# A change to a kernel

A Trainium2 kernel in raw Bass. Each change is traced through the code before it is run; then its result is given, and at the end why.

## The inputs

From the reference program:

~~~python
kernel_name = 'mk_sandwich_d1_jaxref_r8_95e8ee'
~~~

The reference program's inputs, by name, type and shape:

~~~text
L0_attn_hidden_size: float32 [4, 512, 512]
L0_attn_Wq_c: float32 [192, 512]
L0_attn_bq_c: float32 [192]
L0_attn_Wq_up: float32 [6144, 192]
L0_attn_bq_up: float32 [6144]
L0_attn_Wkv_c: float32 [128, 512]
L0_attn_bkv_c: float32 [128]
L0_attn_Wkv_up: float32 [8192, 64]
L0_attn_bkv_up: float32 [8192]
L0_attn_Wo: float32 [512, 128]
L0_attn_bo: float32 [512]
L0_ffn_w1: float32 [1376, 512]
L0_ffn_w2: float32 [1376, 512]
L0_ffn_w3: float32 [512, 1376]
~~~

## The kernel

This version passes the check below. Parts that the changes do not touch are left out, as marked.

~~~python
from contextlib import ExitStack
import numpy as np
import concourse.bass as bass
from concourse import mybir
F32 = mybir.dt.float32
F32R = mybir.dt.float32r
ALU = mybir.AluOpType
ACT = mybir.ActivationFunctionType
AX_X = mybir.AxisListType.X
P = 128
B, S, H = 4, 512, 512
TOK = B * S
NT = TOK // P
TB = S // P
HT = H // P
NH = 32
QL, C, ROPE, NOPE, VD = 192, 64, 64, 128, 128
PAIRS = NH // 2
NP = B * PAIRS
SCALE = 1.0 / float(np.sqrt(NOPE + ROPE))
EPS = 1e-5
F = 1376
FT = (F + P - 1) // P
FK = [P] * (FT - 1) + [F - (FT - 1) * P]
FP = FT * P
BLK = 64
W1_AT, W2_AT, W3_AT = 0, FT * H, 2 * FT * H
W3_Q = 4
CH = 256
NCH = -(-(W3_AT + W3_Q * F) // CH)
QCOLS = NCH * CH
LEAD = NCH - NP
assert LEAD == 2
# ... lines 34 to 38 left out
STEPS = [float(v) for v in _NF4[1:] - _NF4[:-1]]
LEVELS = len(BOUNDS)
# ... lines 41 to 47 stand in the diff
        engine.wait_ge(semaphore, value)
def layout(nc):
    m = {}
    def put(at, items):
        for name, shape, dt in items:
            size = 4 * int(np.prod(shape[1:]))
            m[name] = nc.alloc_sbuf_tensor_at(name, shape, dt, offset=at)
            at += (size + 31) // 32 * 32
        assert at <= SBUF_END, (items[-1][0], at)
        return at
    shared = put(SBUF_AT, [
        ("ident", [P, P], F32), ("osum", [P, TOK], F32), ("bv_sum", [P, 1], F32),
# ... lines 60 to 72 left out
    put(quant, [
# ... lines 74 to 76 left out
        ("ctx", [P, 2, S], F32),
        ("inv_sum", [P, 2, S], F32),
        ("negmax", [P, 8], F32), ("rowsum", [P, 2, 8], F32), ("rinv", [P, 2, 8], F32),
    ])
    put(kept, [
        ("x_all", [P, NT, H], F32), ("x_norm", [P, TB, H], F32),
        ("xt_hi", [P, HT, S], F32R), ("xt_lo", [P, HT, S], F32R), ("kv_f", [P, S], F32),
        ("wkv_hi", [P, HT, P], F32R), ("wkv_lo", [P, HT, P], F32R), ("bqc", [P, 2], F32), ("bkvc", [P, 1], F32),
        ("wn_in", [P, HP, 2, 2 * P], F32), ("wk_in", [P, HP, 2, C], F32), ("wr_in", [P, HP, 2, 2, ROPE], F32),
        ("bqn", [P, NH], F32), ("bqr", [P, NH], F32), ("bv", [P, NH], F32),
        ("st1", [P, TB, 6], F32), ("mv1", [P, TB, 2], F32), ("sd1", [P, TB], F32), ("rs1", [P, TB], F32), ("eps1", [P, 1], F32), ("fence1", [P, 1], F32),
# ... lines 88 to 109 stand in the diff
                 woT, bo, w_ffn, ident, out):
    with ExitStack() as ctx:
        m = layout(nc)
        banks = ctx.enter_context(nc.psum_tensor("banks", [P, 8, 512], F32))
        inv_row = nc.dram_tensor("inv_row", (2, 2, P, TB), F32, kind="Internal").ap()
        c_rows = nc.dram_tensor("c_rows", (P, B, TB, C), F32, kind="Internal").ap()
        dq = nc.dram_tensor("dq", (P, QCOLS), F32, kind="Internal").ap()
        def sem(name):
# ... lines 118 to 123 stand in the diff
        ident_in, consts_in, wkv_in, wq_in, x_in = (sem(n) for n in ("ident_in", "consts_in", "wkv_in", "wq_in", "x_in"))
        x0_in = [sem(f"x0_in{t}") for t in range(TB)]
        wsplit_hi, wsplit = sem("wsplit_hi"), sem("wsplit")
        ln_stat, ln_var, ln_std, ln_rcp, ln_done = (sem(n) for n in ("ln_stat", "ln_var", "ln_std", "ln_rcp", "ln_done"))
        xt_psum, xt_hi_done, xt_split = sem("xt_psum"), sem("xt_hi_done"), sem("xt_split")
        proj_psum, proj_hi, proj_split = sem("proj_psum"), sem("proj_hi"), sem("proj_split")
        kvf_done, ct_psum, c_done, c_stored = (sem(n) for n in ("kvf_done", "ct_psum", "c_done", "c_stored"))
        head_in = [sem(f"head_in{i}") for i in range(HP)]
        mh_psum, mh_hi, mh_split = sem("mh_psum"), sem("mh_hi"), sem("mh_split")
        bvs_done, dve_consts, rope_bias = sem("bvs_done"), sem("dve_consts"), sem("rope_bias")
        chunk_in, chunk_out = ([sem(f"{n}{u}") for u in range(2)] for n in ("chunk_in", "chunk_out"))
        scaled, below_done, above_done, pos_done, pool_step, chunk_done = (
            sem(n) for n in ("scaled", "below_done", "above_done", "pos_done", "pool_step", "chunk_done"))
        m_loaded, c_loaded, wv_loaded = (
            [sem(f"{n}{u}") for u in range(2)] for n in ("m_loaded", "c_loaded", "wv_loaded"))
        q_psum, q_hi, q_split = sem("q_psum"), sem("q_hi"), sem("q_split")
        score_psum, max_done, exp_done, rcp_done = (
            sem(n) for n in ("score_psum", "max_done", "exp_done", "rcp_done"))
# ... lines 142 to 151 stand in the diff
        x1t_psum, x1t_hi_done, x1t_split = sem("x1t_psum"), sem("x1t_hi_done"), sem("x1t_split")
        gate_psum, up_psum, silu_done, hid_done, h_hi_done, h_split = (
            sem(n) for n in ("gate_psum", "up_psum", "silu_done", "hid_done", "h_hi_done", "h_split"))
        down_psum, out_read, out_done, stored = sem("down_psum"), sem("out_read"), sem("out_done"), sem("stored")
        blk = ctx.enter_context(nc.Block())
        @blk.sync
        def _(sp):
            for t in range(TB):
                sp.dma_start(m["x_all"][:, t, :], x_tiles[t]).then_inc(x0_in[t], 16)
            sp.dma_start(m["ident"][:, :], ident).then_inc(ident_in, 16)
# ... lines 162 to 171 left out
            for b in range(1, B):
# ... lines 173 to 176 left out
                sp.dma_start(m["x_all"][:, TB * b:TB * (b + 1), :], x_batch[:, b, :, :]).then_inc(x_in, 16)
# ... lines 178 to 186 left out
            def load_m(n, u, first=False):
# ... lines 188 to 190 left out
                sp.dma_start(m["m_now"][:, u, :, :, :, :].bitcast(F32),
                             m["m_all"][:, bass.ds(2 * g, 2), :, :, :].bitcast(F32)).then_inc(m_loaded[u], 16)
                sp.dma_start(m["bias_now"][:, u, :], m["q_bias"][:, bass.ds(2 * g, 2)]).then_inc(m_loaded[u], 16)
            def load_c(n, u, first=False):
                if not first:
                    sp.wait_ge(ctx_psum, n - 1)
                sp.dma_start(m["c_now"][:, u, :, :], c_rows[:, bass.ds(n // PAIRS, 1), :, :]).then_inc(c_loaded[u], 16)
            def load_wv(n, u, first=False):
                if not first:
                    sp.wait_ge(o_psum, n - 1)
                sp.dma_start(m["wv_now"][:, u, :], wv_upT[:, bass.ds((n % PAIRS) * VD, VD)]).then_inc(wv_loaded[u], 16)
# ... lines 202 to 207 left out
            sp.wait_ge(c_done, B)
# ... lines 209 to 217 left out
            def load_inv(n, u):
                sp.wait_ge(inv_stored[u], 8 * (n - u) + 16)
                for s in range(2):
                    sp.dma_start(m["inv_sum"][s * C:(s + 1) * C, u, :],
# ... lines 222 to 228 stand in the diff
                load_c(n, u, first)
                if begun:
                    load_inv(n - 1, 1 - u)
                if begun:
                    store_chunk(n + LEAD - 1, 1 - u)
# ... lines 234 to 239 stand in the diff
                for u in range(2):
# ... lines 241 to 272 stand in the diff
                sp.wait_ge(stored, 16 * (b + 1))
                if b + 2 < B:
                    load_x1(b + 2)
        @blk.tensor
        def _(pe):
            def three(o, lhs, rhs, first=True, last=True):
                pe.matmul(o, lhs[0], rhs[1], start=first, stop=False)
                pe.matmul(o, lhs[1], rhs[0], start=False, stop=False)
                return pe.matmul(o, lhs[0], rhs[0], start=False, stop=last)
# ... lines 282 to 333 left out
            def queries(n, s, u):
                j = 2 * n + s
                if s == 0:
                    pe.wait_ge(m_loaded[u], 16 * (n - u) + 32)
                if not (isinstance(j, int) and j == 0):
                    pe.wait_ge(q_split, j)
# ... lines 340 to 354 left out
            def attend(n, u, j):
                if j == 0:
                    pe.wait_ge(probt_done, 8 * n + 8)
                    pe.wait_ge(c_loaded[u], 8 * (n - u) + 16)
                    after(pe, o_added, n)
# ... lines 360 to 363 left out
                    last.then_inc(ctx_psum, 1)
            def values(n, u):
# ... lines 366 to 371 stand in the diff
                    k = 8 * n + tau
                    if t == 0:
                        pe.wait_ge(q_split, 2 * n + s + 1)
                    if not (isinstance(k, int) and k < 4):
                        pe.wait_ge(exp_done, k - 3)
                    tok = bass.ds((n // PAIRS) * S, S)
                    three(bank(t), (m["qe_hi"][:, s, t * P:(t + 1) * P], m["qe_lo"][:, s, t * P:(t + 1) * P]),
# ... lines 379 to 386 left out
                        values(n - 2, u)
                    if tau == 4 and not last:
# ... lines 389 to 394 stand in the diff
                prelude(b)
            prelude(B - 1, last=True)
            pe.wait_ge(proj_split, 3 * B)
            pe.wait_ge(c_done, B)
            step(0, 0, first=True)
            step(1, 1)
            with pe.Fori(1, NP // 2 - 1) as i:
                for u in range(2):
                    step(2 * i + u, u)
            step(NP - 2, 0)
            step(NP - 1, 1, last=True)
# ... lines 406 to 423 stand in the diff
                    pe.wait_ge(x1t_split, TB * b + t - 1)
                for k in range(HT):
# ... lines 426 to 459 stand in the diff
                    after(pe, out_read, TB * b)
                rows = FK[i]
                for t in range(TB):
                    last = three(bank(4 + t), (m["h_hi"][0:rows, i % 2, t * P:(t + 1) * P],
# ... lines 464 to 488 stand in the diff
                return act.activation(o, i, ACT.Identity if "bias" in kw else ACT.Copy, **kw)
            act.dma_start(m["wkv"][:, :, :], wkv_cT).then_inc(wkv_in, 16)
            act.dma_start(m["wq"][:, :, :], wq_cT).then_inc(wq_in, 16)
            def deviation_x(b):
                act.wait_ge(ln_var, b + 1)
                act.activation(m["sd1"][:, :], m["mv1"][:, :, 1], ACT.Sqrt, bias=m["eps1"][:, 0:1]).then_inc(ln_std, 1)
            def turned_x_hi(b, t):
                act.wait_ge(xt_psum, TB * b + t + 1)
                if t == 0:
                    after(act, proj_psum, 3 * b)
                split_hi(m["xt_hi"][:, :, t * P:(t + 1) * P],
                         bank(t % 2).rearrange("p (k q) -> p k q", k=HT)).then_inc(xt_hi_done, 1)
# ... lines 501 to 510 left out
            def projections_hi(b):
                tok = bass.ds(b * S, S)
                for j, (hi, bias) in enumerate(((m["kv_hi"], m["bkvc"][:, 0:1]), (m["qa_hi"], m["bqc"][:, 0:1]),
                                                (m["qb"], m["bqc"][:, 1:2]))):
                    act.wait_ge(proj_psum, 3 * b + j + 1)
                    split_hi(hi[:, tok], bank(2 + j), bias=bias).then_inc(proj_hi, 1)
# ... lines 517 to 533 left out
            split_hi(m["wkv_hi"][:, :, :], m["wkv"][:, :, :]).then_inc(wsplit_hi, 1)
            act.wait_ge(dve_consts, 1)
            deviation_x(0)
            act.wait_ge(wq_in, 16)
            split_hi(m["wq_hi"][:, :, :], m["wq"][:, :, :]).then_inc(wsplit_hi, 1)
# ... lines 539 to 542 left out
            prelude(B - 1, last=True)
            def queries_hi(j, s, u):
# ... lines 545 to 547 left out
                split_hi(m["qe_hi"][:, s, :], bank(6), bias=m["bias_now"][:, u, s:s + 1]).then_inc(q_hi, 1)
            def evacuate(n, tau, u):
                act.wait_ge(probt_psum, 8 * n + tau + 1)
                if tau == 0 and not (isinstance(n, int) and n < 2):
                    act.wait_ge(ctx_psum, n - 1)
# ... lines 553 to 558 stand in the diff
                    if not (first and tau < 4):
                        evacuate(*((n, tau - 4, u) if tau >= 4 else (n - 1, tau + 4, 1 - u)))
# ... lines 561 to 565 left out
                    act.activation(m["prob"][:, tau, :], bank(tau % 4), ACT.Exp, bias=m["negmax"][:, tau:tau + 1],
# ... lines 567 to 572 stand in the diff
            step(0, 0, first=True)
            step(1, 1)
            with act.Fori(1, NP // 2 - 1) as i:
                for u in range(2):
                    step(2 * i + u, u)
            step(NP - 2, 0)
# ... lines 579 to 592 stand in the diff
                act.wait_ge(var, 2 * b + n + 1 if which == "a" else b + 1)
                act.activation(sd[:, :], mv[:, :, 1], ACT.Sqrt, bias=m["eps2"][:, 0:1]).then_inc(std, 1)
            def turned_hi(b, t):
                act.wait_ge(x1t_psum, TB * b + t + 1)
                if t == 0:
# ... lines 598 to 620 stand in the diff
                    if i == 0 and not first:
                        deviation("b", b - 1, 0)
                    act.wait_ge(hid_done, FT * b + i + 1)
# ... lines 624 to 635 stand in the diff
                        turned_hi(b + 1, t)
            batch(0, first=True)
            with act.Fori(1, B - 1) as b:
                batch(b)
            batch(B - 1, last=True)
            deviation("b", B - 1, 0)
        @blk.gpsimd
        def _(pool):
            def blocks(ap):
                return ap.rearrange("p (k e) -> p k e", e=BLK)
            def chunk(n, u):
                for i in range(NEG):
# ... lines 648 to 651 left out
                    pool.tensor_tensor(m["w_neg"][:, :], m["below"][:, i, :],
                                       m["minus1"][:, :] if i == 0 else m["w_neg"][:, :], ALU.add).then_inc(pool_step, 1)
                pool.wait_ge(pos_done, n + 1)
                pool.wait_ge(pool_step, (NEG + 1) * n + NEG)
                pool.tensor_tensor(m["w_neg"][:, :], m["w_neg"][:, :], m["w_pos"][:, u, :], ALU.add).then_inc(pool_step, 1)
                pool.wait_ge(pool_step, (NEG + 1) * n + NEG + 1)
                if not (isinstance(n, int) and n < 2):
                    pool.wait_ge(chunk_out[u], 8 * (n - u))
                pool.tensor_tensor(blocks(m["w_out"][:, u, :]), blocks(m["w_neg"][:, :]),
                                   m["w_max"][:, u, :].unsqueeze(2).to_broadcast((P, CH // BLK, BLK)),
                                   ALU.mult).then_inc(chunk_done, 1)
            pool.wait_ge(dve_consts, 3)
# ... lines 664 to 669 left out
        def _(dve):
            def f32(ap):
                return ap.bitcast(F32)
            def split_lo(o, full, hi):
                return dve.tensor_tensor(o, full, f32(hi), ALU.subtract)
# ... lines 675 to 757 left out
            def projection_lo(b, j):
                lo, hi, bias, r = ((m["kv_lo"], m["kv_hi"], m["bkvc"][:, 0:1], 0),
# ... lines 760 to 798 left out
            dve.memset(m["osum"][:, :], 0.0).then_inc(dve_consts, 1)
            dve.wait_ge(consts_in, 80)
            dve.tensor_reduce(m["bv_sum"][:, :], m["bv"][:, :], AX_X, ALU.add).then_inc(bvs_done, 1)
# ... lines 802 to 805 left out
            def queries_lo(j, s, u):
                dve.wait_ge(q_hi, j + 1)
                dve.scalar_tensor_tensor(out=m["qe_lo"][:, s, :], in0=bank(6), scalar=m["bias_now"][:, u, s:s + 1],
                                         in1=f32(m["qe_hi"][:, s, :]), op0=ALU.add, op1=ALU.subtract).then_inc(q_split, 1)
            def invert(n, u):
                dve.wait_ge(exp_done, 8 * n + 8)
                dve.reciprocal(m["rinv"][:, u, :], m["rowsum"][:, u, :]).then_inc(rcp_done, 1)
            def normalise(n, u):
                dve.wait_ge(ctx_psum, n + 1)
                dve.wait_ge(inv_loaded[u], 16 * (n - u) + 32)
                dve.tensor_tensor(m["ctx"][:, u, :].rearrange("p (t q) -> p t q", t=TB),
                                  bank(7).rearrange("p (t q) -> p t q", t=TB),
                                  m["inv_sum"][:, u, :].rearrange("p (q t) -> p t q", t=TB), ALU.mult).then_inc(ctx_done, 1)
            def add_output(n):
# ... lines 820 to 825 stand in the diff
                c = n + LEAD
                for tau in range(8):
# ... lines 828 to 843 left out
                    if tau == 4 and not (isinstance(n, int) and n < 2):
# ... lines 845 to 850 stand in the diff
            step(0, 0, first=True)
            step(1, 1)
            with dve.Fori(1, NP // 2 - 1) as i:
                for u in range(2):
                    step(2 * i + u, u)
# ... lines 856 to 973 stand in the diff
                    for t in range(TB):
                        turned_lo(b + 1, t)
            batch(0, first=True)
# ... lines 977 to 982 stand in the diff
           L0_attn_bkv_c, L0_attn_Wkv_up, L0_attn_bkv_up, L0_attn_Wo, L0_attn_bo, L0_ffn_w1, L0_ffn_w2, L0_ffn_w3):
# ... lines 984 to 1000 left out
    for at, w in ((W1_AT, arr(L0_ffn_w1)), (W2_AT, arr(L0_ffn_w2))):
# ... lines 1002 to 1004 left out
    w3 = arr(L0_ffn_w3).reshape(2, P, 2 * F).transpose(1, 0, 2)
# ... lines 1006 to 1034 left out
~~~

## The check

Each version is built for the chip and then run in the instruction-level simulator with its race detector on. The run must end, and the outputs must be finite and agree with the reference within bounds. A version can fail by a data race, a semaphore race, a deadlock, NaN or inf, wrong values, a read of memory that it has not written, or a refusal by the build. The simulator fills memory that was never written with NaN and refuses most reads of bytes that still belong to an earlier tile.

## Change 1, to the kernel above

~~~diff
--- before.py
+++ after.py
@@ -41,7 +41,7 @@
 NEG = int(np.argmin(np.abs(_NF4)))
 POS = LEVELS - NEG
 HP = PAIRS // B
-PROJECT_AT, LN_AT, X1_AT, XN_AT = 2, 6, 7, 8
+PROJECT_AT, LN_AT, X1_AT, X1_LN_AT, XN_AT = 1, 5, 6, 7, 8
 SBUF_AT, SBUF_END = 16512, 229344
 def after(engine, semaphore, value):
     if not (isinstance(value, int) and value <= 0):
@@ -88,22 +88,21 @@
         ("wkv", [P, HT, P], F32), ("wq_hi", [P, HT, 2 * P], F32R), ("wq_lo", [P, HT, 2 * P], F32R),
         ("c_nat", [P, B, TB, C], F32),
     ])
-    x1t_at = put(shared, [
-        ("w1_hi", [P, HT, FP], F32R), ("w1_lo", [P, HT, FP], F32R),
-        ("w2_hi", [P, HT, FP], F32R), ("w2_lo", [P, HT, FP], F32R),
-        ("w3_hi", [P, FT, H], F32R), ("w3_lo", [P, FT, H], F32R),
-    ])
-    put(x1t_at, [
-        ("x1t_hi", [P, HT, S], F32R), ("x1t_lo", [P, HT, S], F32R),
-        ("x1", [P, 2, TB, H], F32), ("xn", [P, TB, H], F32), ("tmp", [P, 2, H], F32),
-        ("gate", [P, S], F32), ("hid", [P, S], F32),
-        ("h_hi", [P, 2, S], F32R), ("h_lo", [P, 2, S], F32R),
+    weights_at = put(shared, [
         ("wo", [P, H], F32), ("bo", [P, H], F32), ("o_now", [P, S], F32),
+        ("x1", [P, 2, TB, H], F32), ("xn", [P, TB, H], F32), ("dq_in", [P, 3, H], F32),
         ("st2", [P, TB, 6], F32), ("mv2", [P, TB, 2], F32), ("sd2", [P, TB], F32), ("rs2", [P, TB], F32),
         ("st3", [P, TB, 6], F32), ("mv3", [P, TB, 2], F32), ("sd3", [P, TB], F32), ("rs3", [P, TB], F32),
         ("eps2", [P, 1], F32), ("fence2", [P, 1], F32),
     ])
-    m["dq_in"] = nc.alloc_sbuf_tensor_at("dq_in", [P, 2, 3, H], F32, offset=x1t_at)
+    put(weights_at, [
+        ("w1_hi", [P, HT, FP], F32R), ("w1_lo", [P, HT, FP], F32R),
+        ("w2_hi", [P, HT, FP], F32R), ("w2_lo", [P, HT, FP], F32R),
+        ("w3_hi", [P, FT, H], F32R), ("w3_lo", [P, FT, H], F32R),
+        ("x1t_hi", [P, HT, S], F32R), ("x1t_lo", [P, HT, S], F32R),
+        ("gate", [P, S], F32), ("hid", [P, S], F32),
+        ("h_hi", [P, 2, S], F32R), ("h_lo", [P, 2, S], F32R),
+    ])
     m["wq"] = m["x_all"][:, NT - TB:NT, :].rearrange("p t d -> p (t d)")[:, 0:2 * HT * P].rearrange("p (k c) -> p k c", k=HT)
     return m
 def block_kernel(nc, x, wq_cT, bq_c, wkv_cT, bkv_c, wq_nope, wq_ropeT, bq_nope, bq_rope, wk_up, wv_upT, bv_up,
@@ -118,6 +117,12 @@
             return ctx.enter_context(nc.semaphore(name))
         def bank(k):
             return banks[:, k, :]
+        def weights_bank(w):
+            if w < 2:
+                return bank(2 + w).rearrange("p (k q) -> p k q", k=HT)
+            return bank(2).rearrange("p (t r q) -> p t r q", t=2, r=2)
+        def w3_view(w3, i):
+            return w3[:, i:i + 1, :].rearrange("p a (t q r) -> p (a t) r q", t=2, r=2)
         x_tiles = x.rearrange("(t p) d -> t p d", p=P)
         out_tiles = out.rearrange("(b t p) d -> p b t d", p=P, t=TB)
         x_batch = x.rearrange("(b t p) d -> p b t d", p=P, t=TB)
@@ -142,10 +147,10 @@
         inv_stored, inv_loaded = ([sem(f"{n}{u}") for u in range(2)] for n in ("inv_stored", "inv_loaded"))
         probt_psum, probt_done = sem("probt_psum"), sem("probt_done")
         ctx_psum, ctx_done, o_psum, o_added = sem("ctx_psum"), sem("ctx_done"), sem("o_psum"), sem("o_added")
-        dq_loaded = [sem(f"dq_loaded{u}") for u in range(2)]
+        dq_loaded = sem("dq_loaded")
         wt_psum, wt_hi, wt_split = sem("wt_psum"), sem("wt_hi"), sem("wt_split")
-        ffn_consts, x1_in, o_now_done, y_psum, y_done, fenced = (
-            sem(n) for n in ("ffn_consts", "x1_in", "o_now_done", "y_psum", "y_done", "fenced"))
+        ffn_consts, x1_in, o_now_done, y_psum, y_done = (
+            sem(n) for n in ("ffn_consts", "x1_in", "o_now_done", "y_psum", "y_done"))
         ln_a_stat, ln_a_var, ln_a_std, ln_a_inv, ln_a_norm, x1_done, xn_done = (
             sem(n) for n in ("ln_a_stat", "ln_a_var", "ln_a_std", "ln_a_inv", "ln_a_norm", "x1_done", "xn_done"))
         ln_b_stat, ln_b_var, ln_b_std, ln_b_inv = (sem(n) for n in ("ln_b_stat", "ln_b_var", "ln_b_std", "ln_b_inv"))
@@ -222,7 +227,12 @@
                                  inv_row[u, s].rearrange("p t -> (p t)").partition_broadcast(C)).then_inc(inv_loaded[u], 16)
             def step(n, u, first=False, last=False):
                 begun = not (first and u == 0)
-                if not last:
+                if last:
+                    sp.wait_ge(m_loaded[1], 16 * (NP - 2) + 32)
+                    sp.dma_start(m["wo"][:, :], woT).then_inc(ffn_consts, 16)
+                    sp.dma_start(m["bo"][:, :], bo.partition_broadcast(P)).then_inc(ffn_consts, 16)
+                    load_x1(0)
+                else:
                     load_m(n + 1, 1 - u, not begun)
                 if begun:
                     store_inv(n - 1, 1 - u)
@@ -234,6 +244,15 @@
                     if not last:
                         load_chunk(n + LEAD + 1, 1 - u)
                 load_wv(n, u, first)
+            def load_x1(b):
+                sp.dma_start(m["x1"][:, b % 2, :, :], x_batch[:, b, :, :]).then_inc(x1_in, 16)
+            def load_dq(i):
+                after(sp, wt_psum, 3 * i)
+                for k, at in ((0, W1_AT), (1, W2_AT)):
+                    sp.dma_start(m["dq_in"][:, k, :], dq[:, bass.ds(at + i * H, H)]).then_inc(dq_loaded, 16)
+                for q in range(W3_Q):
+                    sp.dma_start(m["dq_in"][:, 2, q * P:(q + 1) * P],
+                                 dq[:, bass.ds(W3_AT + q * F + i * P, P)]).then_inc(dq_loaded, 16)
             for n in range(2):
                 step(n, n, first=True)
             with sp.Fori(1, NP // 2 - 1) as i:
@@ -241,32 +260,18 @@
                     step(2 * i + u, u)
             step(NP - 2, 0)
             step(NP - 1, 1, last=True)
+            assert W3_AT + (W3_Q - 1) * F + P <= (NCH - 1) * CH
+            sp.wait_ge(chunk_out[0], 8 * (NCH - 2) + 16)
+            sp.wait_ge(chunk_out[1], 8 * (NCH - 4) + 16)
+            load_dq(0)
             store_inv(NP - 1, 1)
             load_inv(NP - 1, 1)
             store_chunk(NCH - 1, 1)
-            for u in range(2):
-                sp.wait_ge(chunk_out[u], 8 * NCH)
-            sp.wait_ge(o_added, NP)
-            sp.dma_start(m["wo"][:, :], woT).then_inc(ffn_consts, 16)
-            sp.dma_start(m["bo"][:, :], bo.partition_broadcast(P)).then_inc(ffn_consts, 16)
-            def load_x1(b):
-                sp.dma_start(m["x1"][:, b % 2, :, :], x_batch[:, b, :, :]).then_inc(x1_in, 16)
-            def load_dq(i, u):
-                after(sp, wt_psum, 3 * i - 3)
-                for k, at in ((0, W1_AT), (1, W2_AT)):
-                    sp.dma_start(m["dq_in"][:, u, k, :], dq[:, bass.ds(at + i * H, H)]).then_inc(dq_loaded[u], 16)
-                for q in range(W3_Q):
-                    sp.dma_start(m["dq_in"][:, u, 2, q * P:(q + 1) * P],
-                                 dq[:, bass.ds(W3_AT + q * F + i * P, P)]).then_inc(dq_loaded[u], 16)
-            load_x1(0)
-            load_dq(0, 0)
-            load_dq(1, 1)
-            with sp.Fori(1, FT // 2) as j:
-                for u in range(2):
-                    load_dq(2 * j + u, u)
-            load_dq(FT - 1, (FT - 1) % 2)
             sp.wait_ge(x1_in, 16)
             load_x1(1)
+            sp.wait_ge(chunk_out[1], 8 * NCH)
+            with sp.Fori(1, FT) as i:
+                load_dq(i)
             for b in range(B):
                 sp.wait_ge(out_done, TB * (b + 1))
                 sp.dma_start(out_tiles[:, b, :, :], m["x1"][:, b % 2, :, :]).then_inc(stored, 16)
@@ -366,6 +371,20 @@
                 pe.wait_ge(ctx_done, n + 1)
                 pe.wait_ge(wv_loaded[u], 8 * (n - u) + 16)
                 pe.matmul(bank(7), m["wv_now"][:, u, :], m["ctx"][:, u, :], start=True, stop=True).then_inc(o_psum, 1)
+            def turn_weights(i, w):
+                if w == 0:
+                    pe.wait_ge(dq_loaded, 96 * i + 96)
+                after(pe, wt_split, (3 * i, 3 * i - 1, 3 * i + 1)[w])
+                for k in range(4):
+                    last = pe.transpose(bank(2 + w % 2)[:, k * P:(k + 1) * P],
+                                        m["dq_in"][:, w, k * P:(k + 1) * P], m["ident"][:, :])
+                last.then_inc(wt_psum, 1)
+            def project(b, t, o):
+                if t == 0:
+                    pe.wait_ge(o_now_done, b + 1)
+                else:
+                    pe.wait_ge(y_done, TB * b + t)
+                pe.matmul(o, m["o_now"][:, t * P:(t + 1) * P], m["wo"][:, :], start=True, stop=True).then_inc(y_psum, 1)
             def step(n, u, first=False, last=False):
                 for tau in range(8):
                     s, t = tau // 4, tau % 4
@@ -389,6 +408,11 @@
                         queries(n + 1, 0, 1 - u)
                     if tau >= 5 and not first:
                         attend(n - 1, 1 - u, tau - 5)
+                    if last and 3 <= tau < 3 + TB:
+                        if tau == 3:
+                            pe.wait_ge(q_split, 2 * NP)
+                            pe.wait_ge(ffn_consts, 32)
+                        project(0, tau - 3, bank(6))
             pe.wait_ge(ident_in, 16)
             prelude(0, first=True)
             with pe.Fori(1, B - 1) as b:
@@ -406,18 +430,13 @@
             for tau in range(4, 8):
                 transposes(8 * (NP - 1) + tau, tau)
             attend(NP - 2, 0, TB - 1)
+            turn_weights(0, 0)
+            turn_weights(0, 1)
             values(NP - 2, 0)
             for j in range(TB):
                 attend(NP - 1, 1, j)
             values(NP - 1, 1)
-            def project(b, t):
-                if t == 0:
-                    pe.wait_ge(o_now_done, b + 1)
-                    after(pe, x1t_split, TB * b)
-                if t >= 2:
-                    pe.wait_ge(y_done, TB * b + t - 1)
-                pe.matmul(bank(2 + t % 2), m["o_now"][:, t * P:(t + 1) * P], m["wo"][:, :],
-                          start=True, stop=True).then_inc(y_psum, 1)
+            turn_weights(0, 2)
             def turn(b, t):
                 pe.wait_ge(xn_done, TB * b + t + 1)
                 if t >= 2:
@@ -426,34 +445,16 @@
                     last = pe.transpose(bank(2 + t % 2)[:, k * P:(k + 1) * P], m["xn"][:, t, k * P:(k + 1) * P],
                                         m["ident"][:, :])
                 last.then_inc(x1t_psum, 1)
-            def turn_weights(i, u):
-                pe.wait_ge(dq_loaded[u], 48 * (i - u) + 96)
-                after(pe, wt_split, 3 * i)
-                for w in range(3):
-                    for k in range(4):
-                        last = pe.transpose(bank(4 + w)[:, k * P:(k + 1) * P],
-                                            m["dq_in"][:, u, w, k * P:(k + 1) * P], m["ident"][:, :])
-                    last.then_inc(wt_psum, 1)
-            pe.wait_ge(ffn_consts, 32)
-            for t in range(TB):
-                project(0, t)
-            turn_weights(0, 0)
-            turn_weights(1, 1)
-            with pe.Fori(1, FT // 2) as j:
-                for u in range(2):
-                    turn_weights(2 * j + u, u)
-            turn_weights(FT - 1, (FT - 1) % 2)
             for t in range(TB):
                 turn(0, t)
-            pe.wait_ge(wt_split, 3 * FT)
-            def up_and_gate(b, i):
-                for at, hi, lo, used, done in ((0, m["w1_hi"], m["w1_lo"], silu_done, gate_psum),
-                                               (1, m["w2_hi"], m["w2_lo"], hid_done, up_psum)):
-                    after(pe, used, FT * b + i)
-                    for k in range(HT):
-                        last = three(bank(at), (hi[:, k, i * P:(i + 1) * P], lo[:, k, i * P:(i + 1) * P]),
-                                     (m["x1t_hi"][:, k, :], m["x1t_lo"][:, k, :]), k == 0, k == HT - 1)
-                    last.then_inc(done, 1)
+            def up_or_gate(b, i, j):
+                hi, lo, used, done = ((m["w1_hi"], m["w1_lo"], silu_done, gate_psum),
+                                      (m["w2_hi"], m["w2_lo"], hid_done, up_psum))[j]
+                after(pe, used, FT * b + i)
+                for k in range(HT):
+                    last = three(bank(j), (hi[:, k, i * P:(i + 1) * P], lo[:, k, i * P:(i + 1) * P]),
+                                 (m["x1t_hi"][:, k, :], m["x1t_lo"][:, k, :]), k == 0, k == HT - 1)
+                last.then_inc(done, 1)
             def down(b, i):
                 pe.wait_ge(h_split, FT * b + i + 1)
                 if i == 0:
@@ -464,25 +465,39 @@
                                                m["h_lo"][0:rows, i % 2, t * P:(t + 1) * P]),
                                  (m["w3_hi"][0:rows, i, :], m["w3_lo"][0:rows, i, :]), i == 0, i == FT - 1)
                 last.then_inc(down_psum, 1)
-            def batch(b, last=False):
+            def batch(b, first=False, last=False):
                 pe.wait_ge(x1t_split, TB * b + TB)
                 for i in range(FT):
-                    up_and_gate(b, i)
+                    if first:
+                        pe.wait_ge(wt_split, 3 * i + 2)
+                    up_or_gate(b, i, 0)
+                    if first and i + 1 < FT:
+                        turn_weights(i + 1, 0)
+                        if 0 <= i - 1 - PROJECT_AT < TB:
+                            pe.wait_ge(y_done, TB + i - PROJECT_AT)
+                        turn_weights(i + 1, 1)
+                    up_or_gate(b, i, 1)
+                    if first and i + 1 < FT:
+                        turn_weights(i + 1, 2)
                     if PROJECT_AT <= i < PROJECT_AT + TB and not last:
-                        project(b + 1, i - PROJECT_AT)
+                        if first:
+                            pe.wait_ge(wt_split, 3 * i + 5)
+                        project(b + 1, i - PROJECT_AT, bank(3))
                     if i == FT - 1 and not last:
                         turn(b + 1, 0)
                         turn(b + 1, 1)
                     if i >= 1:
+                        if first:
+                            pe.wait_ge(wt_split, 3 * i)
                         down(b, i - 1)
                 if not last:
                     turn(b + 1, 2)
                     turn(b + 1, 3)
                 down(b, FT - 1)
-            batch(0)
+            batch(0, first=True)
             with pe.Fori(1, B - 1) as b:
                 batch(b)
-            batch(B - 1, True)
+            batch(B - 1, last=True)
         @blk.scalar
         def _(act):
             def split_hi(o, i, **kw):
@@ -553,6 +568,10 @@
                 s, t = tau // 4, tau % 4
                 act.activation(m["prob_t"][:, u, s, :, t * P:(t + 1) * P],
                                bank(4 + tau % 2).rearrange("p (j q) -> p j q", j=TB), ACT.Copy).then_inc(probt_done, 1)
+            def sum_of_heads(b):
+                after(act, y_psum, TB * b)
+                act.activation(m["o_now"][:, :], m["osum"][:, bass.ds(b * S, S)], ACT.Identity,
+                               bias=m["bv_sum"][:, 0:1]).then_inc(o_now_done, 1)
             def step(n, u, first=False, last=False):
                 for tau in range(8):
                     k = 8 * n + tau
@@ -567,6 +586,9 @@
                                    accum_out=m["rowsum"][:, u, tau:tau + 1]).then_inc(exp_done, 1)
                     if tau == 1:
                         queries_hi(2 * n + 1, 1, u)
+                    if tau == 2 and last:
+                        act.wait_ge(bvs_done, 1)
+                        sum_of_heads(0)
                     if tau == 5 and not last:
                         queries_hi(2 * n + 2, 0, 1 - u)
             queries_hi(0, 0, 0)
@@ -579,14 +601,6 @@
             step(NP - 1, 1, last=True)
             for tau in range(4, 8):
                 evacuate(NP - 1, tau, 1)
-            act.wait_ge(o_added, NP)
-            for u in range(2):
-                act.wait_ge(chunk_out[u], 8 * NCH)
-            act.wait_ge(bvs_done, 1)
-            def sum_of_heads(b):
-                after(act, y_psum, TB * b)
-                act.activation(m["o_now"][:, :], m["osum"][:, bass.ds(b * S, S)], ACT.Identity,
-                               bias=m["bv_sum"][:, 0:1]).then_inc(o_now_done, 1)
             def deviation(which, b, n):
                 mv, sd, var, std = ((m["mv2"], m["sd2"], ln_a_var, ln_a_std) if which == "a" else
                                     (m["mv3"], m["sd3"], ln_b_var, ln_b_std))
@@ -598,23 +612,22 @@
                     after(act, up_psum, FT * b)
                 split_hi(m["x1t_hi"][:, :, t * P:(t + 1) * P],
                          bank(2 + t % 2).rearrange("p (k q) -> p k q", k=HT)).then_inc(x1t_hi_done, 1)
-            def weights_hi(i):
-                for w, hi in ((0, m["w1_hi"]), (1, m["w2_hi"])):
-                    act.wait_ge(wt_psum, 3 * i + w + 1)
-                    split_hi(hi[:, :, bass.ds(i * P, P)],
-                             bank(4 + w).rearrange("p (k q) -> p k q", k=HT)).then_inc(wt_hi, 1)
-                act.wait_ge(wt_psum, 3 * i + 3)
-                split_hi(m["w3_hi"][:, bass.ds(i, 1), :].rearrange("p a (t q r) -> p (a t) r q", t=2, r=2),
-                         bank(6).rearrange("p (t r q) -> p t r q", t=2, r=2)).then_inc(wt_hi, 1)
-            sum_of_heads(0)
+            def weights_hi(i, w):
+                act.wait_ge(wt_psum, 3 * i + w + 1)
+                o = ((m["w1_hi"], m["w2_hi"])[w][:, :, i * P:(i + 1) * P] if w < 2 else w3_view(m["w3_hi"], i))
+                split_hi(o, weights_bank(w)).then_inc(wt_hi, 1)
             deviation("a", 0, 0)
+            weights_hi(0, 0)
+            weights_hi(0, 1)
             deviation("a", 0, 1)
-            with act.Fori(0, FT) as i:
-                weights_hi(i)
+            weights_hi(0, 2)
             for t in range(TB):
                 turned_hi(0, t)
             def batch(b, first=False, last=False):
                 for i in range(FT):
+                    if first and i + 1 < FT:
+                        weights_hi(i + 1, 0)
+                        weights_hi(i + 1, 1)
                     act.wait_ge(gate_psum, FT * b + i + 1)
                     after(act, hid_done, FT * b + i)
                     act.activation(m["gate"][:, :], bank(0), ACT.Silu).then_inc(silu_done, 1)
@@ -624,12 +637,14 @@
                     if i >= 2:
                         act.wait_ge(down_psum, FT * b + i - 1)
                     split_hi(m["h_hi"][:, i % 2, :], m["hid"][:, :]).then_inc(h_hi_done, 1)
+                    if first and i + 1 < FT:
+                        weights_hi(i + 1, 2)
                     if not last:
                         if i == PROJECT_AT - 1:
                             sum_of_heads(b + 1)
                         if i == LN_AT:
                             deviation("a", b + 1, 0)
-                        if i == X1_AT:
+                        if i == X1_LN_AT:
                             deviation("a", b + 1, 1)
                 if not last:
                     for t in range(TB):
@@ -820,6 +835,68 @@
                 dve.wait_ge(o_psum, n + 1)
                 o = m["osum"][:, bass.ds((n // PAIRS) * S, S)]
                 dve.tensor_tensor(o, bank(7), o, ALU.add).then_inc(o_added, 1)
+            def rows(name, t):
+                return m[name][:, t, :]
+            def st_mv(a, t):
+                return m[a][:, t, :]
+            def aggregate(st, mv, stat, var, count):
+                dve.wait_ge(stat, count)
+                dve.memset(m["fence2"][:, :], 0.0)
+                for t in range(TB):
+                    last = dve.bn_aggr(st_mv(mv, t), st_mv(st, t))
+                last.then_inc(var, 1)
+            def attention_row(b, t, y):
+                dve.wait_ge(y_psum, TB * b + t + 1)
+                if t == 0:
+                    after(dve, x1t_psum, TB * b)
+                dve.tensor_tensor(rows("xn", t), y, m["bo"][:, :], ALU.add).then_inc(y_done, 1)
+            def row_moments(b, t):
+                dve.wait_ge(y_done, TB * b + t + 1)
+                dve.bn_stats(st_mv("st2", t), rows("xn", t)).then_inc(ln_a_stat, 1)
+            def y_moments(b):
+                aggregate("st2", "mv2", ln_a_stat, ln_a_var, 2 * TB * b + TB)
+            def invert_std(which, count):
+                std, inv, sd, rs = ((ln_a_std, ln_a_inv, "sd2", "rs2") if which == "a" else
+                                    (ln_b_std, ln_b_inv, "sd3", "rs3"))
+                dve.wait_ge(std, count)
+                dve.reciprocal(m[rs][:, :], m[sd][:, :]).then_inc(inv, 1)
+                dve.wait_ge(inv, count)
+            def normalise_y(b):
+                invert_std("a", 2 * b + 1)
+                for t in range(TB):
+                    dve.tensor_scalar(rows("xn", t), rows("xn", t), m["mv2"][:, t, 0:1], m["rs2"][:, t:t + 1],
+                                      ALU.subtract, ALU.mult).then_inc(ln_a_norm, 1)
+            def add_x(b):
+                dve.wait_ge(x1_in, 16 * b + 16)
+                x1 = m["x1"][:, bass.ds(b % 2, 1), :, :]
+                for t in range(TB):
+                    dve.wait_ge(ln_a_norm, TB * b + t + 1)
+                    dve.tensor_tensor(x1[:, 0, t, :], x1[:, 0, t, :], rows("xn", t), ALU.add).then_inc(x1_done, 1)
+            def x1_moments(b):
+                x1 = m["x1"][:, bass.ds(b % 2, 1), :, :]
+                dve.wait_ge(x1_done, TB * b + TB)
+                dve.memset(m["fence2"][:, :], 0.0)
+                for t in range(TB):
+                    dve.bn_stats(st_mv("st2", t), x1[:, 0, t, :]).then_inc(ln_a_stat, 1)
+                aggregate("st2", "mv2", ln_a_stat, ln_a_var, 2 * TB * b + 2 * TB)
+            def make_xn(b):
+                invert_std("a", 2 * b + 2)
+                x1 = m["x1"][:, bass.ds(b % 2, 1), :, :]
+                for t in range(TB):
+                    dve.tensor_scalar(rows("xn", t), x1[:, 0, t, :], m["mv2"][:, t, 0:1], m["rs2"][:, t:t + 1],
+                                      ALU.subtract, ALU.mult).then_inc(xn_done, 1)
+            def turned_lo(b, t):
+                dve.wait_ge(x1t_hi_done, TB * b + t + 1)
+                split_lo(m["x1t_lo"][:, :, t * P:(t + 1) * P], bank(2 + t % 2).rearrange("p (k q) -> p k q", k=HT),
+                         m["x1t_hi"][:, :, t * P:(t + 1) * P]).then_inc(x1t_split, 1)
+            def weights_lo(i, w):
+                dve.wait_ge(wt_hi, 3 * i + w + 1)
+                if w < 2:
+                    hi, lo = ((m["w1_hi"], m["w1_lo"]), (m["w2_hi"], m["w2_lo"]))[w]
+                    hi, lo = hi[:, :, i * P:(i + 1) * P], lo[:, :, i * P:(i + 1) * P]
+                else:
+                    hi, lo = w3_view(m["w3_hi"], i), w3_view(m["w3_lo"], i)
+                split_lo(lo, weights_bank(w), hi).then_inc(wt_split, 1)
             LEVELS_AT = {1: (0,), 3: (1, 2), 4: (3,), 5: (4, 5), 6: (6,), 7: (7,)}
             assert sum(map(len, LEVELS_AT.values())) == POS
             def step(n, u, first=False, last=False):
@@ -845,6 +922,13 @@
                         add_output(n - 2)
                     if tau == 6 and not last:
                         queries_lo(2 * n + 2, 0, 1 - u)
+                    if last and tau == 3:
+                        dve.memset(m["eps2"][:, :], EPS).then_inc(dve_consts, 1)
+                        dve.wait_ge(ffn_consts, 32)
+                    if last and tau >= 4:
+                        attention_row(0, tau - 4, bank(6))
+                        if tau >= 5:
+                            row_moments(0, tau - 5)
                     for i in LEVELS_AT.get(tau, ()):
                         level(c, u, i)
             queries_lo(0, 0, 0)
@@ -856,118 +940,67 @@
             step(NP - 2, 0)
             step(NP - 1, 1, last=True)
             invert(NP - 1, 1)
+            row_moments(0, TB - 1)
+            y_moments(0)
             normalise(NP - 2, 0)
+            normalise_y(0)
             add_output(NP - 2)
+            add_x(0)
             normalise(NP - 1, 1)
+            x1_moments(0)
             add_output(NP - 1)
-            dve.memset(m["eps2"][:, :], EPS).then_inc(dve_consts, 1)
-            dve.wait_ge(ffn_consts, 32)
-            def rows(name, t):
-                return m[name][:, t, :]
-            def aggregate(st, mv, stat, var, count):
-                dve.wait_ge(stat, count)
-                dve.memset(m["fence2"][:, :], 0.0)
-                for t in range(TB):
-                    last = dve.bn_aggr(st_mv(mv, t), st_mv(st, t))
-                last.then_inc(var, 1)
-            def st_mv(a, t):
-                return m[a][:, t, :]
-            def attention_row(b, t):
-                dve.wait_ge(y_psum, TB * b + t + 1)
-                if t == 0:
-                    after(dve, x1t_psum, TB * b)
-                dve.tensor_tensor(rows("xn", t), bank(2 + t % 2), m["bo"][:, :], ALU.add).then_inc(y_done, 1)
-            def ln_y(b):
-                dve.wait_ge(y_done, TB * b + TB)
-                for t in range(TB):
-                    dve.bn_stats(st_mv("st2", t), rows("xn", t)).then_inc(ln_a_stat, 1)
-                aggregate("st2", "mv2", ln_a_stat, ln_a_var, 2 * TB * b + TB)
-            def invert_std(which, count):
-                std, inv, sd, rs = ((ln_a_std, ln_a_inv, "sd2", "rs2") if which == "a" else
-                                    (ln_b_std, ln_b_inv, "sd3", "rs3"))
-                dve.wait_ge(std, count)
-                dve.reciprocal(m[rs][:, :], m[sd][:, :]).then_inc(inv, 1)
-                dve.wait_ge(inv, count)
-            def make_x1(b):
-                invert_std("a", 2 * b + 1)
-                for t in range(TB):
-                    dve.tensor_scalar(rows("xn", t), rows("xn", t), m["mv2"][:, t, 0:1], m["rs2"][:, t:t + 1],
-                                      ALU.subtract, ALU.mult).then_inc(ln_a_norm, 1)
-                dve.wait_ge(x1_in, 16 * b + 16)
-                x1 = m["x1"][:, bass.ds(b % 2, 1), :, :]
-                for t in range(TB):
-                    dve.wait_ge(ln_a_norm, TB * b + t + 1)
-                    dve.tensor_tensor(x1[:, 0, t, :], x1[:, 0, t, :], rows("xn", t), ALU.add).then_inc(x1_done, 1)
-                dve.wait_ge(x1_done, TB * b + TB)
-                dve.memset(m["fence2"][:, :], 0.0)
-                for t in range(TB):
-                    dve.bn_stats(st_mv("st2", t), x1[:, 0, t, :]).then_inc(ln_a_stat, 1)
-                aggregate("st2", "mv2", ln_a_stat, ln_a_var, 2 * TB * b + 2 * TB)
-            def make_xn(b):
-                invert_std("a", 2 * b + 2)
-                x1 = m["x1"][:, bass.ds(b % 2, 1), :, :]
-                for t in range(TB):
-                    dve.tensor_scalar(rows("xn", t), x1[:, 0, t, :], m["mv2"][:, t, 0:1], m["rs2"][:, t:t + 1],
-                                      ALU.subtract, ALU.mult).then_inc(xn_done, 1)
-            def turned_lo(b, t):
-                dve.wait_ge(x1t_hi_done, TB * b + t + 1)
-                split_lo(m["x1t_lo"][:, :, t * P:(t + 1) * P], bank(2 + t % 2).rearrange("p (k q) -> p k q", k=HT),
-                         m["x1t_hi"][:, :, t * P:(t + 1) * P]).then_inc(x1t_split, 1)
-            def weights_lo(i):
-                for w, hi, lo in ((0, m["w1_hi"], m["w1_lo"]), (1, m["w2_hi"], m["w2_lo"])):
-                    dve.wait_ge(wt_hi, 3 * i + w + 1)
-                    split_lo(lo[:, :, bass.ds(i * P, P)], bank(4 + w).rearrange("p (k q) -> p k q", k=HT),
-                             hi[:, :, bass.ds(i * P, P)]).then_inc(wt_split, 1)
-                dve.wait_ge(wt_hi, 3 * i + 3)
-                at = bass.ds(i, 1)
-                split_lo(m["w3_lo"][:, at, :].rearrange("p a (t q r) -> p (a t) r q", t=2, r=2),
-                         bank(6).rearrange("p (t r q) -> p t r q", t=2, r=2),
-                         m["w3_hi"][:, at, :].rearrange("p a (t q r) -> p (a t) r q", t=2, r=2)).then_inc(wt_split, 1)
-            for t in range(TB):
-                attention_row(0, t)
-            ln_y(0)
-            make_x1(0)
+            dve.wait_ge(chunk_out[1], 8 * NCH)
+            weights_lo(0, 0)
+            weights_lo(0, 1)
             make_xn(0)
-            weights_lo(0)
-            with dve.Fori(1, FT) as i:
-                weights_lo(i)
+            weights_lo(0, 2)
             for t in range(TB):
                 turned_lo(0, t)
-            def finish(b):
+            def down_moments(b):
                 dve.wait_ge(down_psum, FT * b + FT)
                 for t in range(TB):
                     dve.bn_stats(st_mv("st3", t), bank(4 + t)).then_inc(ln_b_stat, 1)
                 aggregate("st3", "mv3", ln_b_stat, ln_b_var, TB * b + TB)
+            def normalise_down(b):
                 invert_std("b", b + 1)
+                for t in range(TB):
+                    dve.tensor_scalar(rows("xn", t), bank(4 + t), m["mv3"][:, t, 0:1], m["rs3"][:, t:t + 1],
+                                      ALU.subtract, ALU.mult).then_inc(out_read, 1)
+            def finish(b):
                 x1 = m["x1"][:, bass.ds(b % 2, 1), :, :]
                 for t in range(TB):
-                    if t >= 2:
-                        dve.wait_ge(out_done, TB * b + t - 1)
-                    dve.tensor_scalar(rows("tmp", t % 2), bank(4 + t), m["mv3"][:, t, 0:1], m["rs3"][:, t:t + 1],
-                                      ALU.subtract, ALU.mult).then_inc(out_read, 1)
-                    if t >= 1:
-                        add_x1(b, x1, t - 1)
-                add_x1(b, x1, TB - 1)
-            def add_x1(b, x1, t):
-                dve.wait_ge(out_read, TB * b + t + 1)
-                dve.tensor_tensor(x1[:, 0, t, :], x1[:, 0, t, :], rows("tmp", t % 2), ALU.add).then_inc(out_done, 1)
+                    dve.wait_ge(out_read, TB * b + t + 1)
+                    dve.tensor_tensor(x1[:, 0, t, :], x1[:, 0, t, :], rows("xn", t), ALU.add).then_inc(out_done, 1)
             def batch(b, first=False, last=False):
                 if not first:
-                    finish(b - 1)
+                    down_moments(b - 1)
+                    normalise_down(b - 1)
                 for i in range(FT):
+                    if first and i + 1 < FT:
+                        weights_lo(i + 1, 0)
+                        weights_lo(i + 1, 1)
                     dve.wait_ge(silu_done, FT * b + i + 1)
                     dve.wait_ge(up_psum, FT * b + i + 1)
                     after(dve, h_split, FT * b + i)
                     dve.tensor_tensor(m["hid"][:, :], bank(1), m["gate"][:, :], ALU.mult).then_inc(hid_done, 1)
                     dve.wait_ge(h_hi_done, FT * b + i + 1)
                     split_lo(m["h_lo"][:, i % 2, :], m["hid"][:, :], m["h_hi"][:, i % 2, :]).then_inc(h_split, 1)
+                    if first and i + 1 < FT:
+                        weights_lo(i + 1, 2)
+                    if i == 0 and not first:
+                        finish(b - 1)
                     if not last:
+                        if PROJECT_AT <= i < PROJECT_AT + TB:
+                            attention_row(b + 1, i - PROJECT_AT, bank(3))
                         if PROJECT_AT < i <= PROJECT_AT + TB:
-                            attention_row(b + 1, i - PROJECT_AT - 1)
+                            row_moments(b + 1, i - PROJECT_AT - 1)
                         if i == LN_AT:
-                            ln_y(b + 1)
+                            y_moments(b + 1)
                         if i == X1_AT:
-                            make_x1(b + 1)
+                            normalise_y(b + 1)
+                            add_x(b + 1)
+                        if i == X1_LN_AT:
+                            x1_moments(b + 1)
                         if i == XN_AT:
                             make_xn(b + 1)
                 if not last:
@@ -977,6 +1010,8 @@
             with dve.Fori(1, B - 1) as b:
                 batch(b)
             batch(B - 1, last=True)
+            down_moments(B - 1)
+            normalise_down(B - 1)
             finish(B - 1)
 _OUT = (B, S, H)
 def kernel(L0_attn_hidden_size, L0_attn_Wq_c, L0_attn_bq_c, L0_attn_Wq_up, L0_attn_bq_up, L0_attn_Wkv_c,
~~~

### Trace

1. The hunks, in order.
 - Constants: the AT indices become PROJECT 1, LN 5, X1 6, X1_LN 7, XN 8.
 - Layout: `wo, bo, o_now, x1, xn, dq_in` and statistics move to `shared`; weights, `x1t`, `gate`, `hid`, `h` follow at `weights_at`; `tmp` goes; `dq_in` loses its double buffer.
 - Helpers: `weights_bank` (banks 2, 3, 2 for w = 0, 1, 2) and `w3_view`.
 - Semaphores: one `dq_loaded`; `fenced` dropped.
 - sp: wo, bo, x1 load in the last attention step; `load_dq(0)` precedes the last chunk store; one-slot dq loop.
 - PE: `turn_weights(i, w)` on banks 2/3; `project` takes its output bank; projection 0 moves into the last step (bank 6); weight turning is spread over `batch(0)`.
 - ACT: `sum_of_heads(0)` moves into the last step; waits on `o_added` and `chunk_out` removed; `weights_hi(i, w)` interleaved.
 - DVE: FFN helpers move up and split; attention rows run in the last step; `weights_lo(i, w)` interleaved.

2. Space. The first group is 2048·3 + 16384 + 8192 + 6144 = 36864 B plus about 448 B of statistics = 37312. The second is 6·22528 = 135168, plus 16384 for x1t, 4096 for gate and hid, 8192 for h = 163840. With 16512 + 512 + 8192 + 32 before them the end is 226400, under 229344. Shared items after `bv_sum`, if any, are left out; 2944 B remain. No fault is shown.

3. Do early loads overwrite live attention data? NP = 64. sp waits `m_loaded[1]` ≥ 16·62 + 32 = 1024, which is 32 loads of 32, so the last reads from `m_all` and `q_bias` have landed. `m_loaded[0]` for pair 62 was met by PE before its later scores, whose results sp waited for indirectly. The placement of `m_all` is left out. The wait fits a layout with it first after `shared`. DVE's `eps2` memset and ACT's `o_now` write come after their work on queries of pair 63, which followed PE's wait on the same load. No overlap is shown.

4. Does the last-step projection deadlock or collide on bank 6? PE at tau 3 waits `q_split` ≥ 128, the last DVE reader of bank 6, then `o_now_done` ≥ 1 from ACT at tau 2. `project(0,1)` at tau 4 waits `y_done` ≥ 1, produced by DVE at tau 4; PE has issued score 4 by then. The same shift holds through tau 6, and DVE takes row 3 at tau 7. The placement of `values(n - 2, u)` is left out, so the relation with `add_output` at tau 4 is not fully printed. Nothing printed forms a cycle.

5. Is `dq` read before it is written? NCH = ceil(16768/256) = 66. sp waits `chunk_out[0]` ≥ 8·64 + 16 = 528 (33 stores) and `chunk_out[1]` ≥ 512 (chunks up to 63). `load_dq(0)` ends at column 11264 + 4128 + 128 = 15520, below 65·256 = 16640. Later loads follow `chunk_out[1]` ≥ 528. Each i adds 6·16 = 96 to `dq_loaded`; PE waits 96i + 96, and reload i waits `wt_psum` ≥ 3i. This closes.

6. Banks 2 and 3 on entry to the FFN. `turn_weights(0,0)` and `(0,1)` follow PE's transposes of the last probabilities, which need every Exp of step 63 finished, so the score banks are free. `turn_weights(0, 2)` waits by `(3 * i, 3 * i - 1, 3 * i + 1)[w]`, that is `wt_split` ≥ 1, and reuses bank 2 after `weights_lo(0,0)`. That reuse closes.

7. Who frees bank 2 after `turn_weights(0, 2)`? Its readers are ACT `weights_hi(0, 2)` (waits `wt_psum` ≥ 3) and DVE `weights_lo(0, 2)` (waits `wt_hi` ≥ 3, then reads `weights_bank(2)`, which is `bank(2)`, and raises `wt_split` to 3).
 The next PE instructions are `turn(0, t)`. `turn(0,0)` has one wait, `pe.wait_ge(xn_done, TB * b + t + 1)` = 1; the `x1t_split` wait is only for t ≥ 2. It then transposes into `bank(2 + t % 2)` = bank 2.
 Could `xn_done` ≥ 1 imply the readers finished? DVE order is `weights_lo(0, 0)`, `weights_lo(0, 1)`, `make_xn(0)`, `weights_lo(0, 2)`. The increments come from `make_xn(0)`, ahead of the read. `make_xn(0)` waits `ln_a_std` ≥ 2, from ACT's `deviation("a", 0, 1)`, which stands before `weights_hi(0, 2)`. So neither read is ordered before the PE write.

8. Can another edge order them? Between `turn_weights(0, 2)` and `turn(0, 0)` stands only a definition. `wt_split` is next waited on inside `batch(0, first=True)`, after all four `turn(0, t)`. The removed code had `pe.wait_ge(wt_split, 3 * FT)` after the turns but kept weights in banks 4 to 6, so turns on banks 2 and 3 never met them; the move to bank 2 removes that separation. The Trainium skill's PSUM page says concurrent access by TensorE and another engine to one bank and quadrant raises a collision, and asks for semaphores by bank. None is present. On DVE, three `tensor_scalar` rows remain between the first `xn_done` increment and the read of bank 2, so PE can readily overwrite the w3 tile first; `w3_lo` would then subtract from `xn` transposed.

9. For t = 1, bank 3 held weights (0,1). `weights_lo(0,1)` precedes `make_xn(0)` on DVE and itself waited for ACT, so that write is ordered.

10. The end of `batch(0)`. `turn_weights(10, 2)` fills bank 2 at i = 9. At i = 10 PE waits `wt_split` ≥ 32, then `hid_done` ≥ 10, and calls `turn(1, 0)` on bank 2. `weights_lo(10, 2)`, which makes 33, comes on DVE after `hid_done` 10, and `xn_done` 5 was raised at i = 8. The wait on 33 belongs to `down(10)`, later. The same missing edge appears a second time, less tight in time.

11. Other first-batch reuses. `turn_weights(i+1, 0)` waits 3i + 3; `project` on bank 3 waits 3i + 5, the split of weights (i+1, 1); the following `turn_weights(i+1, 1)` waits `y_done` for the previous row (i = 2 gives 5, row 0 of batch 1). These close.

12. The deciding fault is step 7: PE writes bank 2 in `turn(0, 0)` with no order against the ACT and DVE reads of the w3 tile there. It is unordered on every schedule and met before step 10's repeat. Wrong w3 values would be its consequence, but the unordered PSUM access is reported first. The forecast is a data race.

Verdict before the run: it fails with a data race (chance of passing: 5 in 100).

### Result

The version failed with a data race.

~~~text
PsumBankConflict: PSUM bank conflict (core 0): PE WRITE(banks) and the earlier Activation READ(banks) both use PSUM bank 2, partitions 0-31, and nothing orders them: the earlier instruction is Activation instruction #1247 and engine PE is only synchronized with Activation instructions through #1246.
Prior Instruction I-3923 : ACT Activation wait:S[wt_psum]>=3 out=[dt.float32r@w3_hi_128_set:[[5632, 128], [256, 2], [1, 2], [2, 128]]] in=[dt.float32@banks_set+1024:[[4096, 128], [1, 512]], 0, 1, 0] func=ActivationFunctionType.Copy  update:S[wt_hi]++1
Current Instruction I-1712 :  PE Matmult wait:S[xn_done]>=1 out=[dt.float32@banks_set+1024:[[4096, 128], [1, 128]]] in=[dt.float32@ident_49_set:[[128, 128], [1, 128]], dt.float32@xn_112_set:[[2048, 128], [1, 128]]] start_tensor_calc=True stop_tensor_calc=True is_transpose=True tile_size=(128, 128) tile_position=(0, 0) 
~~~

## Trying a fix

Steps 7 and 8 found it: Activation #1247, waiting `wt_psum`>=3, is `weights_hi(0, 2)` reading bank 2. PE's I-1712, waiting `xn_done`>=1, is `turn(0, 0)`. PE needs `wt_split` at 3 there, and at `3 * FT` where step 10 found the repeat.

~~~diff
--- before.py
+++ after.py
@@ -446,4 +446,5 @@
                                         m["ident"][:, :])
                 last.then_inc(x1t_psum, 1)
+            pe.wait_ge(wt_split, 3)
             for t in range(TB):
                 turn(0, t)
@@ -485,4 +486,6 @@
                         project(b + 1, i - PROJECT_AT, bank(3))
                     if i == FT - 1 and not last:
+                        if first:
+                            pe.wait_ge(wt_split, 3 * FT)
                         turn(b + 1, 0)
                         turn(b + 1, 1)
~~~

`wt_split` 3 follows the DVE read and, through `wt_hi`, the Activation read. It needs only `make_xn(0)` and weights already turned, so no cycle forms. The count 33 comes from `weights_lo(10, 2)` at i = 9, which needs nothing that PE issues after the new wait. No memory or semaphore is added. The remaining risk is an overlap with a buffer in the left-out layout, or a later fault that the early stop hid. Chance of passing: 85 in 100.

The patched version passed the check.

The patched version passed, with both waits together; no run tested either alone, and it was not run on a chip. The patch cures the fault. Each wait forbids only an overlap with the last w3 split on bank 2, which the rule forbids too. The DVE wait on `chunk_out[1]` stands ahead of `make_xn(0)`, so `turn(0, 0)` already depended on it through `xn_done`. By the code, moving `weights_lo(0, 2)` ahead of `make_xn(0)` would also mend the first place (not run).

## Why change 1 failed

The deciding rule is in the Trainium skill's PSUM page: two engines on one bank and quadrant must be ordered. Before change 1, w3 used bank 6, while the `turn` calls used banks 2 and 3. A run on a chip can go wrong: the page reports `PSUM_COLLISION` and wrong reads, and without overlap DVE could still read overwritten data (not run).

The trace in hindsight. Step 7 decided it, with the exact pair; step 8 found no other edge.
Step 10 is false in "The wait on 33 belongs to `down(10)`": `down(10)` waits `h_split` ≥ 11, and in the failing version PE has no wait of `wt_split` ≥ 33. That `h_split` wait does order later work after `weights_lo(10, 2)`. The second missing edge itself is real by the code, was not run to, and the patched version has it closed by `3 * FT` = 33.
Steps 3 and 4 rested partly on left-out lines (placement of `m_all`, of `values`), and step 2 on any left-out items in `shared`; the patched version, which leaves those lines alone, settles them for the check only.

To carry over. When a change moves a producer into a PSUM bank that a later TensorE write reuses, check that some wait, direct or through other engines, orders that write after every read still due from the bank. A semaphore that the reader's engine raises earlier in its queue than the read does not do so.
